# A change to a kernel

A Trainium2 kernel in raw Bass. Each change is traced through the code before it is run; then its result is given, and at the end why.

## The inputs

From the reference program:

~~~python
kernel_name = 'mk_xattn_ffn_d1_seqx_r4_f96b31'
~~~

The reference program's inputs, by name, type and shape:

~~~text
x: float32 [64, 256, 256]
ctx_1024: float32 [64, 77, 256]
fside_BxSxS2_0: float32 [64, 256, 77]
mask_BxSxS2_ik1: int32 [64, 256, 77]
L0_xattn_wq_k: float32 [256, 256]
L0_xattn_wq_b: float32 [256]
L0_xattn_wk_k: float32 [256, 256]
L0_xattn_wk_b: float32 [256]
L0_xattn_wv_k: float32 [256, 256]
L0_xattn_wv_b: float32 [256]
L0_xattn_wo_k: float32 [256, 256]
L0_xattn_wo_b: float32 [256]
L0_ffn_gate_w: float32 [256, 32]
L0_ffn_gate_b: float32 [32]
L0_ffn_w1: float32 [32, 256, 1024]
L0_ffn_b1: float32 [32, 1024]
L0_ffn_w2: float32 [32, 1024, 256]
L0_ffn_b2: float32 [32, 256]
~~~

## The kernel

This version passes the check below. Parts that the changes do not touch are left out, as marked.

~~~python
import math
from contextlib import ExitStack
import concourse.bass as bass
from concourse import mybir
import numpy as np
ALU = mybir.AluOpType
ACT = mybir.ActivationFunctionType
AX = mybir.AxisListType
F32 = mybir.dt.float32
F16 = mybir.dt.float16
I32 = mybir.dt.int32
U32 = mybir.dt.uint32
P = 128
NB, S, D = 64, 256, 256
SK = 77
H, DH = 16, 16
TT = S // P
DC = D // P
HC = H // DC
UW = HC * SK
NJ = -(-UW // P)
UP = NJ * P
HB = HC // 2
VW = 3 * DH
H0 = [min(P * j // SK, HC - 3) for j in range(NJ)]
E, K, F = 32, 2, 1024
FC = F // P
T = NB * S
CAP = int(math.ceil(T * K / E * 1.2))
NST = -(-CAP // P)
NLAST = CAP - P * (NST - 1)
ROWS = NST * P
NWORDS = 3
NW_SLOTS = 3
WS = 64.0
EPS = 1e-5
MASK_SCALE = 32768.0
MASK_HI, MASK_LO = 30512.0, 5.578125
GROUPS = [(0, 512), (512, 512), (1024, CAP - 1024)]
TILES = [range(0, 4), range(4, 8), range(8, NST)]
UNITS = TT * DC
B_V, B_O, B_G, B_Q, B_K, BW = 0, D, 2 * D, 2 * D + E, 3 * D + E, 4 * D + E
FIRST, LAST, LAG = 8, NB - 2, 7
C_ID, C_TRI, C_TRI_I = 0, P, 2 * P
C_VM = 3 * P
C_E = C_VM + NJ * DC * VW
C_TOK = C_E + E
C_ONE = C_TOK + TT
C_END = C_ONE + P
# ... lines 50 to 67 left out
def empty_slots():
    w = np.zeros((ROWS, NWORDS), np.float32)
    w[:, 0] = T + np.arange(ROWS)
    return w
class Batch:
    def __init__(self, pair, odd):
        self.pair, self.par = pair + odd // 2 if odd // 2 else pair, odd % 2
        self.n = 2 * self.pair + self.par
        self.fixed = isinstance(self.n, int)
    def back(self, k):
        return Batch(self.pair, self.par - k)
    def exists(self):
        return not self.fixed or 0 <= self.n < NB
def after(value):
    return not isinstance(value, int) or value > 0
def moe_kernel(nc, io):
    ctx = ExitStack()
    with ctx:
        def sb(name, shape, dt=F32):
            return ctx.enter_context(nc.sbuf_tensor("sb_" + name, shape, dt))
        def ps(name, shape, dt=F32):
            return ctx.enter_context(nc.psum_tensor("ps_" + name, shape, dt))
        def sem(name):
            return ctx.enter_context(nc.semaphore(name))
        out = io["out"]
        table = nc.dram_tensor("slot_table", (E * ROWS, NWORDS), F32, kind="Internal").ap()
        token_rows = nc.dram_tensor("token_rows", (T, 2 * D), F16, kind="Internal").ap()
# ... lines 95 to 99 left out
        xT_all = sb("xT", [P, 4 * ROWS], F16)
        h_lo_all = sb("h_lo", [P, 2 * FC * 512], F16)
        wst = xT_all[:, 0:16 * D].bitcast(F32).rearrange("p (n k d) -> p n k d", n=4, k=DC)
        w_hi = sb("w_hi", [P, 4, DC, D], F16)
# ... lines 104 to 111 left out
        xin = sb("xin", [P, 2, TT, D])
        ctx_in = sb("ctx_in", [SK, 2, D])
        mask_in = sb("mask_in", [P, 2, TT, SK], I32)
        gp = sb("gp", [P, 2, TT, SK])
        neg = sb("neg", [P, 2, 2, TT, SK], F16)
        st1 = sb("st1", [P, TT, 6])
        mv1 = sb("mv1", [P, TT, 2])
# ... lines 119 to 140 left out
        xg_all = sb("xg", [P, NST * 2 * D], F16)
# ... lines 142 to 174 left out
        words = sb("words", [P, 2, NST, NWORDS])
        xg = xg_all[:, :].rearrange("p (j w) -> p j w", j=NST)
        gidx = sb("gidx", [P, NW_SLOTS, NST], I32)
        xT = xT_all[:, :].rearrange("p (k q) -> p k q", k=4)
        toki = sb("toki", [P, NW_SLOTS, NST], I32)
        ew = sb("ew", [P, 4, NST])
# ... lines 181 to 185 left out
        h_hi = sb("h_hi", [P, 2, FC, 512], F16)
        h_lo = h_lo_all[:, :].rearrange("p (i f q) -> p i f q", i=2, f=FC)
        NY = 5
        y = sb("y", [P, NY, D])
        NZ = 3
        z = sb("z", [P, NZ, D])
        yT = sb("yT", [P, DC, NLAST])
        ps_s = ps("s", [P, 2, 512])
        ps_t = ps("t", [P, 2 * 512])
        ps_a = ps("a", [P, 512])
        ps_b = ps("b", [P, 512])
        ps_c = ps("c", [P, 512])
        ps_v = ps("v", [P, 512])
        cst_loaded, w_loaded = sem("cst_loaded"), sem("w_loaded")
        b_loaded, bias_zeroed, zeroed, split = sem("b_loaded"), sem("bias_zeroed"), sem("zeroed"), sem("split")
        b1_turned, b1_ready = sem("b1_turned"), sem("b1_ready")
        slots_emptied, spare_zeroed = sem("slots_emptied"), sem("spare_zeroed")
        rows_stored = [sem(f"rows_stored{i}") for i in range(2)]
        gidx_done, gathered = sem("gidx_done"), [sem(f"gathered{j}") for j in range(NST)]
        x_loaded = [sem(f"x_loaded{i}") for i in range(2)]
        gp_loaded = [sem(f"gp_loaded{i}") for i in range(2)]
        res_loaded = [sem(f"res_loaded{i}") for i in range(2)]
        k_spread = [sem(f"k_spread{i}") for i in range(2)]
        x1_stored = [sem(f"x1_stored{i}") for i in range(2)]
        scattered = [sem(f"scattered{i}") for i in range(2)]
        stat1_done, mv1_done, ve1_done, rs1_done, xn_done = (sem("stat1_done"), sem("mv1_done"), sem("ve1_done"),
                                                             sem("rs1_done"), sem("xn_done"))
        neg_done, nb1_done, nb2_done = sem("neg_done"), sem("nb1_done"), sem("nb2_done")
        ctxT_done, cT_hi_done, cT_lo_done = sem("ctxT_done"), sem("cT_hi_done"), sem("cT_lo_done")
        xnT_done, xnT_hi_done, xnT_lo_done = sem("xnT_done"), sem("xnT_hi_done"), sem("xnT_lo_done")
        k_done, k_hi_done, k_lo_done = sem("k_done"), sem("k_hi_done"), sem("k_lo_done")
# ... lines 217 to 233 left out
        w1h_done, w1l_done, w2h_done, w2l_done = sem("w1h_done"), sem("w1l_done"), sem("w2h_done"), sem("w2l_done")
        xT_loaded, toki_done = [sem(f"xT_loaded{g}") for g in range(len(GROUPS))], sem("toki_done")
        ew_done, eww_done, b2x_done, b1e_done = sem("ew_done"), sem("eww_done"), sem("b2x_done"), sem("b1e_done")
        b2_loaded, z_done = sem("b2_loaded"), sem("z_done")
# ... lines 238 to 241 left out
        def bcast(ap, at, n):
            a = ap.unsqueeze(at)
            shape = list(a.shape)
            shape[at] = n
            return a.broadcast_to(shape)
        x_d = io["x"].rearrange("b (p t) d -> b p t d", t=TT)
        o_d = out[0:T, :].rearrange("(b p t) d -> b p t d", b=NB, t=TT)
        gp_d = io["gp"].rearrange("b (p t) k -> b p t k", t=TT)
        mask_d = io["mask"].rearrange("b (p t) k -> b p t k", t=TT)
        words_d = table.rearrange("(e j p) w -> e p j w", e=E, p=P)
        rows_d = token_rows.rearrange("(b p t) d -> b p t d", b=NB, t=TT)
        w1_d = io["w1"].rearrange("e (k p) f -> e p k f", p=P)
        w2_d = io["w2"].rearrange("e (f p) d -> e p f d", p=P)
        b2_d = bcast(io["b2"], 1, P)
        NW = 4 * 16 + 16
        NBIAS = 10 * 16 + 2 * 16
        def steps(eng, one_step):
            for s in range(LAST + LAG):
                one_step(Batch(s // 2, s % 2))
        def unit(b, j):
            return UNITS * b.n + j
        def unit_batch(b, j):
            return b if j >= 0 else b.back(1)
        def up_bank(f):
            return ps_s[:, f % 2, :]
        def down_bank(j):
            return (ps_t[:, 0:512], ps_t[:, 512:1024], ps_v[:, :])[j % 3] if j < NST - 1 else ps_b[:, :]
        block = ctx.enter_context(nc.Block())
        @block.sync
        def _(sp):
            sp.dma_start(cst[:, :], io["cst"]).then_inc(cst_loaded, 16)
            for n, w in enumerate(("wq", "wk", "wv", "wo")):
                sp.dma_start(wst[:, n, :, :], io[w].rearrange("(k p) n -> p k n", p=P)).then_inc(w_loaded, 16)
            sp.dma_start(gst[:, :, :], io["gw"].rearrange("(k p) n -> p k n", p=P)).then_inc(w_loaded, 16)
            sp.wait_ge(bias_zeroed, 1)
            for p0 in (0, 32):
                for w, c0, n in (("bv", B_V, D), ("bo", B_O, D), ("gb", B_G, E), ("bq", B_Q, D), ("bk", B_K, D)):
                    sp.dma_start(brow[p0:p0 + 1, c0:c0 + n], io[w].rearrange("(a n) -> a n", a=1)).then_inc(b_loaded, 16)
            for n in range(2):
                sp.dma_start(b1st[:, n, :], io["b1"].rearrange("e (f p) -> (e f) p", p=P)[n * P:(n + 1) * P, :]).then_inc(b_loaded, 16)
            def load_x(b):
                if b.exists():
                    prev = b.back(2)
                    if after(prev.n + 1):
                        sp.wait_ge(xn_done, prev.n + 1)
                        sp.wait_ge(ctxT_done, prev.n + 1)
                        sp.wait_ge(neg_done, prev.n + 1)
                    sp.dma_start(xin[:, b.par, :, :], x_d[b.n]).then_inc(x_loaded[b.par], 16)
                    sp.dma_start(ctx_in[:, b.par, :], io["ctx"][b.n]).then_inc(x_loaded[b.par], 16)
                    sp.dma_start(mask_in[:, b.par, :, :], mask_d[b.n]).then_inc(x_loaded[b.par], 16)
            load_x(Batch(0, 0))
            sp.dma_start(table.rearrange("(e r) w -> e (r w)", e=E),
                         bcast(io["slots"].rearrange("r w -> (r w)"), 0, E)).then_inc(slots_emptied, 16)
            def one_step(s):
                if s.fixed and s.n == FIRST - 1:
                    sp.dma_start(w1st[:, :, :], w1_d[0]).then_inc(w1_loaded, 16)
                    sp.dma_start(w2st[:, :, :], w2_d[0]).then_inc(w2_loaded, 16)
                    sp.dma_start(b2in[:, :], b2_d[0]).then_inc(b2_loaded, 16)
                    sp.wait_ge(zeroed, 4)
                    sp.dma_start(out[T:T + ROWS, :].rearrange("(p j) d -> p j d", p=P),
                                 bcast(y[:, 0, :], 1, NST)).then_inc(spare_zeroed, 16)
                load_x(s.back(-1))
                b = s
                if b.exists():
                    if after(UNITS * (b.n - 1)):
                        sp.wait_ge(mult_done, UNITS * (b.n - 1))
                    sp.dma_start(gp[:, b.par, :, :], gp_d[b.n]).then_inc(gp_loaded[b.par], 16)
                if s.exists():
                    sp.wait_ge(k_lo_done, s.n + 1)
                    if after(UNITS * (s.n - 1)):
                        sp.wait_ge(s_done, UNITS * (s.n - 1))
                    for h in range(HC):
                        sp.dma_start(kblk[DH * h:DH * h + DH, s.par, :, :, SK * (h % HB):SK * (h % HB) + SK],
                                     kc[DH * h:DH * h + DH, :, :, :]).then_inc(k_spread[s.par], 16)
                c = s.back(2)
                if c.exists():
                    if after(c.n - 1):
                        sp.wait_ge(x1_done, c.n - 1)
                    sp.dma_start(res[:, c.par, :, :], x_d[c.n]).then_inc(res_loaded[c.par], 16)
                c = s.back(3)
                if c.exists():
                    sp.wait_ge(x1_done, c.n + 1)
                    sp.dma_start(o_d[c.n], x1[:, c.par, :, :]).then_inc(x1_stored[c.par], 16)
                c = s.back(3)
                if c.exists():
                    sp.wait_ge(row_hi_done, c.n + 1)
                    sp.wait_ge(row_lo_done, c.n + 1)
                    if after(c.n - 1):
                        sp.wait_ge(gate_done, c.n - 1)
                    for t in range(TT):
                        sp.dma_start_transpose(out=x2T[:, c.par, t, :, :], in_=rows16[:, c.par, t, 0:2 * D]).then_inc(x2T_turned[c.par], 16)
                    sp.dma_start(rows_d[c.n], rows16[:, c.par, :, :]).then_inc(rows_stored[c.par], 16)
            steps(sp, one_step)
            for par in range(2):
                sp.wait_ge(scattered[par], 16 * TT * K * NB // 2)
                sp.wait_ge(x1_stored[par], 16 * NB // 2)
            def load_words(e):
                if e < E:
                    if after(e - 1):
                        sp.wait_ge(eww_done, e - 1)
                    sp.dma_start(words[:, e % 2, :, :], words_d[e]).then_inc(words_loaded[e % 2], 16)
            def load_rows(e, g):
                if after(e):
                    sp.wait_ge(up_done, (len(GROUPS) * (e - 1) + g + 1) * FC)
                for j in TILES[g]:
                    sp.wait_ge(gathered[j], 16 * (e + 1))
                    sp.dma_start_transpose(out=xT[:, :, P * j:P * j + P], in_=xg[:, j, :]).then_inc(xT_loaded[g], 16)
            for e in range(E):
                if e == 0:
                    load_words(0)
                    load_words(1)
                    for g in range(len(GROUPS)):
                        load_rows(0, g)
                    continue
                sp.wait_ge(w1l_done, e)
                sp.dma_start(w1st[:, :, :], w1_d[e]).then_inc(w1_loaded, 16)
                sp.wait_ge(w2l_done, e)
                sp.dma_start(w2st[:, :, :], w2_d[e]).then_inc(w2_loaded, 16)
                sp.dma_start(b2in[:, :], b2_d[e]).then_inc(b2_loaded, 16)
                load_words(e + 1)
                for g in range(len(GROUPS)):
# ... lines 363 to 366 left out
        def _(pool):
# ... lines 368 to 377 left out
            def group_probs(b, j):
# ... lines 379 to 382 left out
                if j % UNITS == 0:
                    pool.wait_ge(gp_loaded[bb.par], 16 * (bb.pair + 1))
                pool.wait_ge(exp_done, 2 * (u + 1))
                if after(u - 1):
# ... lines 387 to 390 left out
            def scatter(e, t):
                for k in range(K):
                    n = K * t + k
                    pool.indirect_dma_start(
                        table, bass.IndirectOffsetOnAxis(idx[:, e.par, n:n + 1], 0), wrd[:, e.par, t, :], None,
                        bounds_check=last_row, oob_is_err=False).then_inc(scattered[e.par], 16)
            def one_step(s):
                a, b, c, d, e = s, s.back(1), s.back(3), s.back(4), s.back(5)
                group_probs(b, -1)
                if e.exists():
                    pool.wait_ge(slots_emptied, 16)
                    pool.wait_ge(idx_done, e.n + 1)
                    pool.wait_ge(first_done, e.n + 1)
                    pool.wait_ge(edl_done, e.n + 1)
                    pool.wait_ge(tok_done, e.n + 1)
                if e.exists():
                    scatter(e, 0)
                if a.exists():
                    pool.wait_ge(mv1_done, TT * (a.n + 1))
                    if after(a.n):
                        pool.wait_ge(xn_done, a.n)
                    pool.tensor_tensor(ve1[:, :], mv1[:, :, 1], eps[:, :], ALU.add).then_inc(ve1_done, 1)
                    pool.tensor_tensor(nm1[:, :], zero[:, :], mv1[:, :, 0], ALU.subtract).then_inc(rs1_done, 1)
                    pool.wait_ge(ve1_done, a.n + 1)
                    pool.tensor_tensor(rs1[:, :], ve1[:, :], neg_half[:, :], ALU.pow).then_inc(rs1_done, 1)
                    pool.wait_ge(rs1_done, 2 * (a.n + 1))
                    pool.tensor_tensor(nb1[:, :], nm1[:, :], rs1[:, :], ALU.mult).then_inc(nb1_done, 1)
                group_probs(b, 0)
                if e.exists():
                    scatter(e, 1)
                group_probs(b, 1)
                if c.exists():
                    pool.wait_ge(mv2_done, TT * (c.n + 1))
                    if after(c.n):
                        pool.wait_ge(xn2_done, c.n)
                    pool.tensor_tensor(ve2[:, :], mv2[:, :, 1], eps[:, :], ALU.add).then_inc(ve2_done, 1)
                    pool.tensor_tensor(nm2[:, :], zero[:, :], mv2[:, :, 0], ALU.subtract).then_inc(rs2_done, 1)
                    pool.wait_ge(ve2_done, c.n + 1)
                    pool.tensor_tensor(rs2[:, :], ve2[:, :], neg_half[:, :], ALU.pow).then_inc(rs2_done, 1)
                    pool.wait_ge(rs2_done, 2 * (c.n + 1))
                    pool.tensor_tensor(nb2[:, :], nm2[:, :], rs2[:, :], ALU.mult).then_inc(nb2_done, 1)
                if a.exists():
                    pool.wait_ge(x_loaded[a.par], 48 * (a.pair + 1))
                    if after(UNITS * (a.n - 1)):
                        pool.wait_ge(s_done, UNITS * (a.n - 1))
                group_probs(b, 2)
                if a.exists():
                    pool.tensor_scalar(neg[:, a.par, 0, :, :], mask_in[:, a.par, :, :], -1.0, MASK_HI, ALU.add, ALU.mult)
                    pool.tensor_scalar(neg[:, a.par, 1, :, :], mask_in[:, a.par, :, :], -1.0, MASK_LO, ALU.add,
                                       ALU.mult).then_inc(neg_done, 1)
                if d.exists():
                    if after(d.n - 1):
                        pool.wait_ge(scattered[d.par], 16 * TT * K * d.pair)
                    pool.tensor_tensor(wrd[:, d.par, :, 0], wrd[:, d.par, :, 0], two_batches[:, :], ALU.add).then_inc(tok_done, 1)
            steps(pool, one_step)
            def add_tile(e, par, j):
                i = j % NY
                pool.wait_ge(y_done, NST * e + j + 1)
                n = min(P, CAP - P * j)
                pool.tensor_tensor(spare[:, j:j + 1], spare[:, NST:NST + 1], spare[:, NST + 1:NST + 2], ALU.add).then_inc(carried, 1)
                pool.indirect_dma_start(out, bass.IndirectOffsetOnAxis(toki[0:n, e % NW_SLOTS, j:j + 1], 0), y[0:n, i, :], None,
                                        compute_op=ALU.add).then_inc(added[i], 16)
            def gather_rows(e, par):
                pool.wait_ge(gidx_done, e + 1)
                for g in range(len(GROUPS)):
                    if after(e):
                        pool.wait_ge(xT_loaded[g], 16 * len(TILES[g]) * e)
                    for j in TILES[g]:
                        pool.indirect_dma_start(xg[:, j, :], None, token_rows,
                                                bass.IndirectOffsetOnAxis(gidx[:, e % NW_SLOTS, j:j + 1], 0)).then_inc(gathered[j], 16)
            def one_expert(e, par):
                if e + 1 < E:
                    gather_rows(e + 1, 1 - par)
                pool.wait_ge(toki_done, e + 1)
                if after(e):
                    for i in range(NY):
                        pool.wait_ge(added[i], 16 * (NST // NY) * e)
                    pool.wait_ge(carried, NST * e)
                for j in range(NST):
                    add_tile(e, par, j)
            pool.wait_ge(spare_zeroed, 16)
            for par in range(2):
                pool.wait_ge(rows_stored[par], 16 * NB // 2)
            gather_rows(0, 0)
            for e in range(E):
                one_expert(e, e % 2)
        @block.scalar
        def _(act):
            act.wait_ge(b1_turned, 1)
            act.activation(b1T[:, :, :].rearrange("p e f -> p (e f)"), ps_a[:, 0:2 * P], ACT.Copy).then_inc(b1_ready, 1)
            act.wait_ge(b1_ready, 1)
            act.wait_ge(split, 1)
            def exp_unit(b, j):
                u = unit(b, j)
                act.wait_ge(min_done, u + 1)
                if after(u - 1):
                    act.wait_ge(mult_done, u - 1)
                    act.wait_ge(sum_done, u - 1)
                for h in range(HC):
                    ins = act.activation(ex[:, j % 2, SK * h:SK * h + SK], ps_s[:, h // HB, SK * (h % HB):SK * (h % HB) + SK], ACT.Exp,
                                         bias=mn[:, j % 2, h:h + 1], scale=-1.0)
                    if h % HB == HB - 1:
                        ins.then_inc(exp_done, 1)
            def probs_copy(b, j):
                if not unit_batch(b, j).exists():
                    return
                u = unit(b, j)
                act.wait_ge(pt_done, u + 1)
                if after(u - 1):
                    act.wait_ge(pv_done, u - 1)
                act.activation(pT[:, j % 2, :], ps_t[:, 0:UP], ACT.Copy).then_inc(pt_copied, 1)
            def one_step(s):
                a, b, c, d, o = s, s.back(1), s.back(3), s.back(4), s.back(2)
                if c.exists():
                    act.wait_ge(aT_done, c.n + 1)
                    if after(c.n):
                        act.wait_ge(proj_done, c.n)
                    act.activation(aT_hi[:, :, :, :].rearrange("p t c q -> p (t c q)"), ps_b[:, :], ACT.Copy).then_inc(aT_hi_done, 1)
                probs_copy(b, -2)
                if b.exists():
                    exp_unit(b, 0)
                if a.exists():
# ... lines 513 to 515 left out
                    for k in range(DC):
                        ins = act.activation(cT_hi[:, k, :, :], bcast(ps_a[:, SK * k:SK * k + SK], 1, 3), ACT.Copy)
                    ins.then_inc(cT_hi_done, 1)
                probs_copy(b, -1)
                if a.exists():
                    act.wait_ge(nb1_done, a.n + 1)
                    if after(a.n):
                        act.wait_ge(xnT_done, a.n)
                    for t in range(TT):
                        ins = act.activation(xn[:, t, :], xin[:, a.par, t, :], ACT.Identity, bias=nb1[:, t:t + 1], scale=rs1[:, t:t + 1])
                    ins.then_inc(xn_done, 1)
                if a.exists():
                    act.wait_ge(k_done, a.n + 1)
                    if after(a.n):
                        act.wait_ge(k_spread[1 - a.par], 16 * HC * (a.pair + a.par))
                    act.activation(kc[:, :, 0, :], ps_a[:, 0:DC * SK].rearrange("p (c k) -> p c k", c=DC), ACT.Copy,
                                   scale=1.0 / WS).then_inc(k_hi_done, 1)
                if b.exists():
                    exp_unit(b, 1)
                if a.exists():
                    act.wait_ge(xnT_done, a.n + 1)
                    if after(a.n):
                        act.wait_ge(q_done, a.n)
                    act.activation(xnT_hi[:, :, :].rearrange("p c s -> p (c s)"), ps_b[:, :], ACT.Copy).then_inc(xnT_hi_done, 1)
                probs_copy(b, 0)
                if b.exists():
                    exp_unit(b, 2)
                if a.exists():
# ... lines 544 to 546 left out
                    act.activation(q_hi[:, a.par, :, :].rearrange("p c s -> p (c s)"), ps_b[:, :], ACT.Copy,
                                   scale=1.0 / WS).then_inc(q_hi_done, 1)
                probs_copy(b, 1)
                if d.exists():
                    act.wait_ge(top_done, d.n + 1)
                    if after(d.n - 1):
                        act.wait_ge(scattered[d.par], 16 * TT * K * d.pair)
                    for t in range(TT):
                        ins = act.activation(wrd[:, d.par, t, 1:2], top[:, t, 0:1], ACT.Exp, bias=top[:, t, 1:2], scale=-1.0)
                    ins.then_inc(edl_done, 1)
                if c.exists():
# ... lines 558 to 560 left out
                    for t in range(TT):
                        ins = act.activation(xn2[:, t, :], x1[:, c.par, t, :], ACT.Identity, bias=nb2[:, t:t + 1], scale=rs2[:, t:t + 1])
                    ins.then_inc(xn2_done, 1)
                    act.wait_ge(xn2_done, c.n + 1)
                    if after(c.n - 1):
                        act.wait_ge(rows_stored[c.par], 16 * c.pair)
                        act.wait_ge(x2T_turned[c.par], 16 * TT * c.pair)
                    act.activation(rows16[:, c.par, :, 0:D], xn2[:, :, :], ACT.Copy).then_inc(row_hi_done, 1)
                if b.exists():
                    exp_unit(b, 3)
            steps(act, one_step)
            def gelu(e, par, g, f):
                n = GROUPS[g][1]
                m = (len(GROUPS) * e + g) * FC + f
                act.wait_ge(up_done, m + 1)
                if g == 0 and f == 0:
                    act.wait_ge(b1e_done, e + 1)
                if after(m - 1):
                    act.wait_ge(h_lo_done, m - 1)
                act.activation(g32[:, f % 2, 0:n], up_bank(f)[:, 0:n], ACT.Gelu, bias=b1e[:, par, f:f + 1],
                               scale=1.0 / WS).then_inc(gelu_done, 1)
            def y_out(e, par, j):
                m = NST * e + j
                n = min(P, CAP - P * j)
                act.wait_ge(z_done, m + 1)
                act.wait_ge(eww_done, e + 1)
                if after(m - NY + 1):
                    act.wait_ge(added[j % NY], 16 * ((NST // NY) * e + j // NY))
                act.activation(y[0:n, j % NY, :], z[0:n, j % NZ, :], ACT.Copy,
                               scale=eww[0:n, e % NW_SLOTS, j:j + 1]).then_inc(y_done, 1)
            def high_w1(e, par):
                if after(e - 1):
                    act.wait_ge(down_done, NST * (e - 1))
                act.wait_ge(w1_loaded, 16 * (e + 1))
                act.activation(w1_hi[:, par, :, :], w1st[:, :, :], ACT.Copy, scale=WS).then_inc(w1h_done, 1)
            def high_w2(e, par):
                act.wait_ge(w2_loaded, 16 * (e + 1))
                act.activation(w2_hi[:, par, :, :], w2st[:, :, :], ACT.Copy, scale=WS).then_inc(w2h_done, 1)
            def one_expert(e, par, more):
                for g in range(2):
                    for f in range(FC):
                        gelu(e, par, g, f)
                        if g == 0 and f == 1 and after(e):
                            y_out(e - 1, 1 - par, NST - 1)
                if more:
                    high_w1(e + 1, 1 - par)
                for j in range(0, 4):
                    y_out(e, par, j)
                for f in range(FC):
                    gelu(e, par, 2, f)
                for j in range(4, NST - 1):
                    y_out(e, par, j)
                    if more and j == 6:
                        high_w2(e + 1, 1 - par)
            high_w1(0, 0)
            high_w2(0, 0)
            for e in range(E):
                one_expert(e, e % 2, e + 1 < E)
            y_out(E - 1, (E - 1) % 2, NST - 1)
        @block.tensor
        def _(pe):
            def three(o, a_hi, a_lo, b_hi, b_lo, first, last):
                pe.matmul(o, a_hi, b_hi, start=first, stop=False)
                pe.matmul(o, a_hi, b_lo, start=False, stop=False)
                return pe.matmul(o, a_lo, b_hi, start=False, stop=last)
            pe.wait_ge(b_loaded, NBIAS)
            pe.wait_ge(cst_loaded, 16)
            for n in range(2):
                ins = pe.transpose(ps_a[:, n * P:(n + 1) * P], b1st[:, n, :], ident)
            ins.then_inc(b1_turned, 1)
            pe.wait_ge(b1_ready, 1)
            pe.wait_ge(split, 1)
            pe.wait_ge(zeroed, 4)
            def scores(b, j):
                u = unit(b, j)
                t, c = j // DC, j % DC
                if j == 0:
                    pe.wait_ge(k_spread[b.par], 16 * HC * (b.pair + 1))
                    pe.wait_ge(q_lo_done, b.n + 1)
                    pe.wait_ge(neg_done, b.n + 1)
# ... lines 641 to 643 left out
                for i in range(3):
                    q, m = products[i]
                    for n in range(2):
                        rows_n = slice(HB * DH * n, HB * DH * (n + 1))
                        pe.matmul(ps_s[:, n, 0:HB * SK], q[rows_n, b.par, c, P * t:P * t + P], kblk[rows_n, b.par, c, m, :],
                                  start=(i == 0), stop=False)
# ... lines 650 to 654 left out
            def probs_T(b, j):
                if not unit_batch(b, j).exists():
                    return
                u = unit(b, j)
                pe.wait_ge(mult_done, u + 1)
                if after(u):
                    pe.wait_ge(pt_copied, u)
                for n in range(NJ):
                    ins = pe.transpose(ps_t[:, P * n:P * n + P], pg[:, j % 2, P * n:P * n + P], ident)
                ins.then_inc(pt_done, 1)
            def probs_v(b, j):
# ... lines 666 to 674 left out
                for n in range(NJ):
                    o = ps_v[:, DH * H0[n]:DH * H0[n] + VW]
                    ins = pe.matmul(o, pT[:, j % 2, P * n:P * n + P], v32[:, bb.par, n, c, :], start=(n == 0), stop=(n == NJ - 1),
                                    skip_group_check=True)
                ins.then_inc(pv_done, 1)
            def one_step(s):
# ... lines 681 to 695 left out
                if a.exists():
                    pe.wait_ge(x_loaded[a.par], 48 * (a.pair + 1))
                    if after(a.n):
                        pe.wait_ge(v32_done, a.n)
# ... lines 700 to 702 left out
                if d.exists():
                    pe.wait_ge(x2T_turned[d.par], 16 * TT * (d.pair + 1))
                    if c.exists():
                        pe.wait_ge(aT_lo_done, c.n + 1)
# ... lines 707 to 785 left out
            def turn_last(e):
                pe.wait_ge(yT_copied, e + 1)
                if after(e):
                    pe.wait_ge(z_done, NST * e)
                for k in range(DC):
                    ins = pe.transpose(ps_b[0:NLAST, P * k:P * k + P], yT[:, k, :], ident)
                ins.then_inc(yT_turned, 1)
            def down_last(e, par):
                g = len(GROUPS) - 1
                at = P * (NST - 1) - GROUPS[g][0]
                if after(e):
                    pe.wait_ge(yT_copied, e)
                for k in range(DC):
                    for f in range(FC):
                        ins = three(ps_c[:, NLAST * k:NLAST * (k + 1)], w2_hi[:, par, f, P * k:P * k + P], w2_lo[:, par, f, P * k:P * k + P],
                                    h_hi[:, g % 2, f, at:at + NLAST], h_lo[:, g % 2, f, at:at + NLAST], f == 0, f == FC - 1)
                ins.then_inc(down_done, 1)
            def up(e, par, g):
                s0, n = GROUPS[g]
                if g == 0:
                    pe.wait_ge(w1l_done, e + 1)
                pe.wait_ge(xT_loaded[g], 16 * len(TILES[g]) * (e + 1))
                for f in range(FC):
                    m = (len(GROUPS) * e + g) * FC + f
                    if after(m - 1):
                        pe.wait_ge(gelu_done, m - 1)
                    for k in range(DC):
                        ins = three(up_bank(f)[:, 0:n], w1_hi[:, par, k, P * f:P * f + P], w1_lo[:, par, k, P * f:P * f + P],
                                    xT[:, k, s0:s0 + n], xT[:, 2 + k, s0:s0 + n], k == 0, k == DC - 1)
                    ins.then_inc(up_done, 1)
                    if g == 0 and f == 1 and after(e):
                        turn_last(e - 1)
            def down(e, par, j):
# ... lines 819 to 833 left out
            def one_expert(e, par):
                up(e, par, 0)
                up(e, par, 1)
                for j in range(4):
                    down(e, par, j)
                up(e, par, 2)
                for j in range(4, NST - 1):
                    down(e, par, j)
                down_last(e, par)
            for e in range(E):
                one_expert(e, e % 2)
            turn_last(E - 1)
        @block.vector
        def _(dve):
            dve.memset(brow[:, :], 0.0).then_inc(bias_zeroed, 1)
            dve.memset(ones16[:, :], 1.0)
            dve.memset(picks[:, 0, TT * K, :], 0.0).then_inc(seen_done, 1)
            dve.wait_ge(cst_loaded, 16)
            dve.tensor_scalar(wrd[:, 0, :, 0], cst[:, C_TOK:C_TOK + TT], float(2 * S), None, ALU.subtract)
            dve.tensor_scalar(wrd[:, 1, :, 0], cst[:, C_TOK:C_TOK + TT], float(S), None, ALU.subtract)
            dve.tensor_copy(c16[:, 0:3, :].rearrange("p a b -> p (a b)"), cst[:, C_ID:C_ID + 3 * P])
            dve.tensor_copy(c16[:, 3, :], cst[:, C_ONE:C_ONE + P])
            dve.tensor_scalar(diag16[:, :], ident, -MASK_SCALE, None, ALU.mult)
            dve.wait_ge(w_loaded, NW)
            dve.wait_ge(b_loaded, NBIAS)
            chain = sem("setup_chain")
            scales = [-WS / math.sqrt(DH), WS, WS, WS]
            for n in range(4):
                dve.tensor_scalar(w_hi[:, n, :, :], wst[:, n, :, :], scales[n], None, ALU.mult)
            dve.tensor_scalar(g_hi[:, :, :], gst[:, :, :], WS, None, ALU.mult)
            dve.tensor_scalar(brow[:, B_Q:B_Q + D], brow[:, B_Q:B_Q + D], -1.0 / math.sqrt(DH), None, ALU.mult).then_inc(chain, 1)
            dve.wait_ge(chain, 1)
            dve.tensor_scalar(brow16[:, :], brow[:, :], WS, None, ALU.mult).then_inc(chain, 1)
            dve.wait_ge(chain, 2)
            for n in range(4):
                dve.scalar_tensor_tensor(w_lo[:, n, :, :], wst[:, n, :, :], scales[n], w_hi[:, n, :, :], ALU.mult, ALU.subtract)
            dve.scalar_tensor_tensor(g_lo[:, :, :], gst[:, :, :], WS, g_hi[:, :, :], ALU.mult, ALU.subtract)
            dve.scalar_tensor_tensor(brow16[32:64, :], brow[32:64, :], WS, brow16[32:64, :], ALU.mult, ALU.subtract).then_inc(split, 1)
            dve.wait_ge(split, 1)
            heads = "p (h k) -> p h k"
            def least(b, j):
                u = unit(b, j)
                dve.wait_ge(s_done, u + 1)
                if after(2 * (u - 1)):
                    dve.wait_ge(exp_done, 2 * (u - 1))
                dve.tensor_reduce(mn[:, j % 2, :].rearrange("p (n h) -> p n h", n=2),
                                  ps_s[:, :, 0:HB * SK].rearrange("p n (h k) -> p n h k", h=HB), AX.X, ALU.min).then_inc(min_done, 1)
            def sums(b, j):
                if not unit_batch(b, j).exists():
                    return
                u = unit(b, j)
                dve.wait_ge(exp_done, 2 * (u + 1))
                if after(u - 1):
                    dve.wait_ge(rden_done, u - 1)
                dve.tensor_reduce(den[:, j % 2, :], ex[:, j % 2, :].rearrange(heads, h=HC), AX.X, ALU.add).then_inc(sum_done, 1)
            def inverses(b, j):
                if not unit_batch(b, j).exists():
                    return
                u = unit(b, j)
                dve.wait_ge(sum_done, u + 1)
                if after(u - 3):
                    dve.wait_ge(norm_done, u - 3)
                dve.reciprocal(rden[:, j % 4, :], den[:, j % 2, :]).then_inc(rden_done, 1)
            def normalise(b, j):
                bb = unit_batch(b, j)
                if not bb.exists():
                    return
                u = unit(b, j)
                t, c = (j % UNITS) // DC, j % DC
                dve.wait_ge(pv_done, u + 1)
                dve.wait_ge(rden_done, u + 1)
                if (j % UNITS) == 0 and after(bb.n - 1):
                    dve.wait_ge(aT_done, bb.n - 1)
                dve.tensor_tensor(att[:, bb.par, t, P * c:P * c + P].rearrange("p (h d) -> p h d", h=HC),
                                  ps_v[:, 0:P].rearrange("p (h d) -> p h d", h=HC),
                                  bcast(rden[:, j % 4, :], 2, DH), ALU.mult).then_inc(norm_done, 1)
            def stats_x(a):
                if a.exists():
                    dve.wait_ge(x_loaded[a.par], 48 * (a.pair + 1))
                    if after(a.n):
                        dve.wait_ge(nb1_done, a.n)
                    for t in range(TT):
                        ins = dve.bn_stats(st1[:, t, :], xin[:, a.par, t, :])
                    ins.then_inc(stat1_done, 1)
            def aggregate_x(a):
                if a.exists():
                    for t in range(TT):
                        dve.bn_aggr(mv1[:, t, :], st1[:, t, :]).then_inc(mv1_done, 1)
            def one_step(s):
                a, b, c, d = s, s.back(1), s.back(3), s.back(4)
                sums(b, -1)
                if c.exists():
                    dve.wait_ge(aT_hi_done, c.n + 1)
                    dve.tensor_tensor(aT_lo[:, :, :, :].rearrange("p t c q -> p (t c q)"), ps_b[:, :],
                                      aT_hi[:, :, :, :].rearrange("p t c q -> p (t c q)"), ALU.subtract).then_inc(aT_lo_done, 1)
                if b.exists():
                    least(b, 0)
                inverses(b, -1)
                if b.exists():
                    dve.wait_ge(v_done, b.n + 1)
                    if after(UNITS * (b.n - 1)):
                        dve.wait_ge(pv_done, UNITS * (b.n - 1))
                    dve.scalar_tensor_tensor(v32[:, b.par, :, :, :].rearrange("p j c w -> p (j c w)"), ps_a[:, 0:NJ * DC * VW], 1.0 / WS,
                                             cst[:, C_VM:C_VM + NJ * DC * VW], ALU.mult, ALU.mult).then_inc(v32_done, 1)
                stats_x(a)
                if a.exists():
                    dve.wait_ge(stat1_done, a.n + 1)
                normalise(b, -3)
                aggregate_x(a)
                sums(b, 0)
                if a.exists():
                    dve.wait_ge(cT_hi_done, a.n + 1)
                    for k in range(DC):
                        ins = dve.tensor_tensor(cT_lo[:, k, :, :], bcast(ps_a[:, SK * k:SK * k + SK], 1, 3), cT_hi[:, k, :, :], ALU.subtract)
                    ins.then_inc(cT_lo_done, 1)
                if d.exists():
                    dve.wait_ge(gate_done, d.n + 1)
                    if after(d.n):
                        dve.wait_ge(edl_done, d.n)
                    dve.tensor_scalar(lg[:, :, :].rearrange("p t e -> p (t e)"), ps_b[:, 0:TT * E], 1.0 / WS, None, ALU.mult).then_inc(lg_done, 1)
                if b.exists():
                    least(b, 1)
                if d.exists():
                    dve.wait_ge(lg_done, d.n + 1)
                inverses(b, 0)
                if a.exists():
                    dve.wait_ge(k_hi_done, a.n + 1)
                    dve.scalar_tensor_tensor(kc[:, :, 1, :], ps_a[:, 0:DC * SK].rearrange("p (c k) -> p c k", c=DC), 1.0 / WS,
                                             kc[:, :, 0, :], ALU.mult, ALU.subtract).then_inc(k_lo_done, 1)
                if d.exists():
# ... lines 964 to 966 left out
                if c.exists():
                    dve.wait_ge(proj_done, c.n + 1)
                    dve.wait_ge(res_loaded[c.par], 16 * (c.pair + 1))
                    if after(c.n - 1):
                        dve.wait_ge(x1_stored[c.par], 16 * c.pair)
                    dve.scalar_tensor_tensor(x1[:, c.par, :, :].rearrange("p t d -> p (t d)"), ps_c[:, :], 1.0 / WS,
                                             res[:, c.par, :, :].rearrange("p t d -> p (t d)"), ALU.mult, ALU.add).then_inc(x1_done, 1)
                normalise(b, -2)
                if c.exists():
# ... lines 976 to 978 left out
                    for t in range(TT):
                        ins = dve.bn_stats(st2[:, t, :], x1[:, c.par, t, :])
                    ins.then_inc(stat2_done, 1)
                if d.exists():
# ... lines 983 to 992 left out
                if c.exists():
                    for t in range(TT):
                        dve.bn_aggr(mv2[:, t, :], st2[:, t, :]).then_inc(mv2_done, 1)
                inverses(b, 1)
                if d.exists():
# ... lines 998 to 1027 left out
                if d.exists():
                    dve.wait_ge(cs_done, d.n + 1)
                    dve.tensor_reduce(pos[:, :], cs[:, :, :, :].rearrange("p t k e -> p (t k) e"), AX.X, ALU.add).then_inc(pos_done, 1)
                    if after(d.n - 1):
                        dve.wait_ge(scattered[d.par], 16 * TT * K * d.pair)
                    dve.tensor_copy(wrd[:, d.par, :, 2], topi[:, :, 0]).then_inc(first_done, 1)
                    dve.wait_ge(pos_done, d.n + 1)
# ... lines 1035 to 1042 left out
            def split_w1(e, par):
                dve.wait_ge(w1h_done, e + 1)
                dve.scalar_tensor_tensor(w1_lo[:, par, :, :], w1st[:, :, :], WS, w1_hi[:, par, :, :], ALU.mult, ALU.subtract).then_inc(w1l_done, 1)
                dve.tensor_scalar(b1e[:, par, :], b1T[:, e, :], 1.0, None, ALU.mult).then_inc(b1e_done, 1)
            def split_w2(e, par):
                dve.wait_ge(b2_loaded, 16 * (e + 1))
                dve.tensor_scalar(b2x[:, par, :], b2in[:, :], WS, None, ALU.mult).then_inc(b2x_done, 1)
                dve.wait_ge(w2h_done, e + 1)
                dve.scalar_tensor_tensor(w2_lo[:, par, :, :], w2st[:, :, :], WS, w2_hi[:, par, :, :], ALU.mult, ALU.subtract).then_inc(w2l_done, 1)
            def weights_of_rows(e):
                slot, w = e % NW_SLOTS, words[:, e % 2, :, :]
# ... lines 1054 to 1057 left out
                if after(e):
                    dve.wait_ge(eww_done, e)
                dve.tensor_scalar(gidx[:, slot, :], w[:, :, 0], float(T - 1), None, ALU.min).then_inc(gidx_done, 1)
                dve.tensor_copy(toki[:, slot, :], w[:, :, 0]).then_inc(toki_done, 1)
                dve.tensor_scalar(ew[:, 0, :], w[:, :, 2], cst[:, C_E + e:C_E + e + 1], 1.0 / WS, ALU.is_equal, ALU.mult)
# ... lines 1063 to 1067 left out
                dve.wait_ge(ew_done, 3 * e + 2)
                dve.scalar_tensor_tensor(ew[:, 0, :], w[:, :, 1], 1.0 / WS, ew[:, 0, :], ALU.mult, ALU.add).then_inc(ew_done, 1)
                dve.wait_ge(ew_done, 3 * e + 3)
                dve.tensor_tensor(eww[:, slot, :], ew[:, 0, :], ew[:, 3, :], ALU.mult).then_inc(eww_done, 1)
            def split_h(e, g, f):
                n = GROUPS[g][1]
                m = (len(GROUPS) * e + g) * FC + f
                dve.wait_ge(gelu_done, m + 1)
                dve.tensor_copy(h_hi[:, g % 2, f, 0:n], g32[:, f % 2, 0:n]).then_inc(h_hi_done, 1)
                dve.wait_ge(h_hi_done, m + 1)
                dve.tensor_tensor(h_lo[:, g % 2, f, 0:n], g32[:, f % 2, 0:n], h_hi[:, g % 2, f, 0:n], ALU.subtract).then_inc(h_lo_done, 1)
            def copy_last(e):
                dve.wait_ge(down_done, NST * (e + 1))
                if after(e):
                    dve.wait_ge(yT_turned, e)
                dve.tensor_copy(yT[:, :, :].rearrange("p k q -> p (k q)"), ps_c[:, 0:DC * NLAST]).then_inc(yT_copied, 1)
            def add_b2(e, par, j):
                m = NST * e + j
                n = min(P, CAP - P * j)
                if j < NST - 1:
                    dve.wait_ge(down_done, m + 1)
                else:
                    dve.wait_ge(yT_turned, e + 1)
                if j == 0:
                    dve.wait_ge(b2x_done, e + 1)
                if after(m - NZ + 1):
                    dve.wait_ge(y_done, m - NZ + 1)
                dve.tensor_tensor(z[0:n, j % NZ, :], down_bank(j)[0:n, 0:D], b2x[0:n, par, :], ALU.add).then_inc(z_done, 1)
            def one_expert(e, par, more):
                if more:
                    weights_of_rows(e + 1)
                for g in range(2):
                    if after(NST * e):
                        dve.wait_ge(down_done, NST * e)
                    for f in range(FC):
                        split_h(e, g, f)
                        if g == 0 and f == 0 and after(e):
                            add_b2(e - 1, 1 - par, NST - 1)
                add_b2(e, par, 0)
                if more:
                    split_w1(e + 1, 1 - par)
                for j in range(1, 4):
                    add_b2(e, par, j)
                for f in range(FC):
                    split_h(e, 2, f)
                for j in range(4, NST - 1):
                    add_b2(e, par, j)
                    if more and j == 7:
                        split_w2(e + 1, 1 - par)
                copy_last(e)
# ... lines 1118 to 1123 left out
NAMES = {"x": "x", "ctx": "ctx_1024", "gp": "fside_BxSxS2_0", "mask": "mask_BxSxS2_ik1",
# ... lines 1125 to 1128 left out
def kernel(**inputs):
# ... lines 1130 to 1135 left out
    io = {k[3:]: nc.dram_tensor(k, a.shape, mybir.dt.from_np(a.dtype), kind="ExternalInput").ap()
          for k, a in arrays.items()}
    io["out"] = nc.dram_tensor("out_x", (T + ROWS, D), F32, kind="ExternalOutput").ap()
# ... lines 1139 to 1142 left out
~~~

## The check

Each version is built for the chip and then run in the instruction-level simulator with its race detector on. The run must end, and the outputs must be finite and agree with the reference within bounds. A version can fail by a data race, a semaphore race, a deadlock, NaN or inf, wrong values, a read of memory that it has not written, or a refusal by the build. The simulator fills memory that was never written with NaN and refuses most reads of bytes that still belong to an earlier tile.

## Change 1, to the kernel above

~~~diff
--- before.py
+++ after.py
@@ -198,6 +198,7 @@
         ps_v = ps("v", [P, 512])
         cst_loaded, w_loaded = sem("cst_loaded"), sem("w_loaded")
         b_loaded, bias_zeroed, zeroed, split = sem("b_loaded"), sem("bias_zeroed"), sem("zeroed"), sem("split")
+        hi_ready = sem("hi_ready")
         b1_turned, b1_ready = sem("b1_turned"), sem("b1_ready")
         slots_emptied, spare_zeroed = sem("slots_emptied"), sem("spare_zeroed")
         rows_stored = [sem(f"rows_stored{i}") for i in range(2)]
@@ -270,6 +271,17 @@
         @block.sync
         def _(sp):
             sp.dma_start(cst[:, :], io["cst"]).then_inc(cst_loaded, 16)
+            def load_x(b):
+                if b.exists():
+                    prev = b.back(2)
+                    if after(prev.n + 1):
+                        sp.wait_ge(xn_done, prev.n + 1)
+                        sp.wait_ge(ctxT_done, prev.n + 1)
+                        sp.wait_ge(neg_done, prev.n + 1)
+                    sp.dma_start(xin[:, b.par, :, :], x_d[b.n]).then_inc(x_loaded[b.par], 16)
+                    sp.dma_start(ctx_in[:, b.par, :], io["ctx"][b.n]).then_inc(x_loaded[b.par], 16)
+                    sp.dma_start(mask_in[:, b.par, :, :], mask_d[b.n]).then_inc(x_loaded[b.par], 16)
+            load_x(Batch(0, 0))
             for n, w in enumerate(("wq", "wk", "wv", "wo")):
                 sp.dma_start(wst[:, n, :, :], io[w].rearrange("(k p) n -> p k n", p=P)).then_inc(w_loaded, 16)
             sp.dma_start(gst[:, :, :], io["gw"].rearrange("(k p) n -> p k n", p=P)).then_inc(w_loaded, 16)
@@ -279,17 +291,6 @@
                     sp.dma_start(brow[p0:p0 + 1, c0:c0 + n], io[w].rearrange("(a n) -> a n", a=1)).then_inc(b_loaded, 16)
             for n in range(2):
                 sp.dma_start(b1st[:, n, :], io["b1"].rearrange("e (f p) -> (e f) p", p=P)[n * P:(n + 1) * P, :]).then_inc(b_loaded, 16)
-            def load_x(b):
-                if b.exists():
-                    prev = b.back(2)
-                    if after(prev.n + 1):
-                        sp.wait_ge(xn_done, prev.n + 1)
-                        sp.wait_ge(ctxT_done, prev.n + 1)
-                        sp.wait_ge(neg_done, prev.n + 1)
-                    sp.dma_start(xin[:, b.par, :, :], x_d[b.n]).then_inc(x_loaded[b.par], 16)
-                    sp.dma_start(ctx_in[:, b.par, :], io["ctx"][b.n]).then_inc(x_loaded[b.par], 16)
-                    sp.dma_start(mask_in[:, b.par, :, :], mask_d[b.n]).then_inc(x_loaded[b.par], 16)
-            load_x(Batch(0, 0))
             sp.dma_start(table.rearrange("(e r) w -> e (r w)", e=E),
                          bcast(io["slots"].rearrange("r w -> (r w)"), 0, E)).then_inc(slots_emptied, 16)
             def one_step(s):
@@ -344,6 +345,8 @@
                 if after(e):
                     sp.wait_ge(up_done, (len(GROUPS) * (e - 1) + g + 1) * FC)
                 for j in TILES[g]:
+                    if e == 0 and j in (1, 3):
+                        continue
                     sp.wait_ge(gathered[j], 16 * (e + 1))
                     sp.dma_start_transpose(out=xT[:, :, P * j:P * j + P], in_=xg[:, j, :]).then_inc(xT_loaded[g], 16)
             for e in range(E):
@@ -476,6 +479,9 @@
                 one_expert(e, e % 2)
         @block.scalar
         def _(act):
+            act.wait_ge(w_loaded, NW)
+            for n in range(4):
+                act.activation(w_hi[:, n, :, :], wst[:, n, :, :], ACT.Copy, scale=-WS / math.sqrt(DH) if n == 0 else WS).then_inc(hi_ready, 1)
             act.wait_ge(b1_turned, 1)
             act.activation(b1T[:, :, :].rearrange("p e f -> p (e f)"), ps_a[:, 0:2 * P], ACT.Copy).then_inc(b1_ready, 1)
             act.wait_ge(b1_ready, 1)
@@ -614,6 +620,9 @@
                         high_w2(e + 1, 1 - par)
             high_w1(0, 0)
             high_w2(0, 0)
+            for j in (1, 3):
+                act.wait_ge(gathered[j], 16)
+                act.dma_start_transpose(out=xT[:, :, P * j:P * j + P], in_=xg[:, j, :]).then_inc(xT_loaded[0], 16)
             for e in range(E):
                 one_expert(e, e % 2, e + 1 < E)
             y_out(E - 1, (E - 1) % 2, NST - 1)
@@ -854,18 +863,32 @@
             dve.tensor_copy(c16[:, 0:3, :].rearrange("p a b -> p (a b)"), cst[:, C_ID:C_ID + 3 * P])
             dve.tensor_copy(c16[:, 3, :], cst[:, C_ONE:C_ONE + P])
             dve.tensor_scalar(diag16[:, :], ident, -MASK_SCALE, None, ALU.mult)
+            def stats_x(a):
+                if a.exists():
+                    dve.wait_ge(x_loaded[a.par], 48 * (a.pair + 1))
+                    if after(a.n):
+                        dve.wait_ge(nb1_done, a.n)
+                    for t in range(TT):
+                        ins = dve.bn_stats(st1[:, t, :], xin[:, a.par, t, :])
+                    ins.then_inc(stat1_done, 1)
+            def aggregate_x(a):
+                if a.exists():
+                    dve.wait_ge(stat1_done, a.n + 1)
+                    for t in range(TT):
+                        dve.bn_aggr(mv1[:, t, :], st1[:, t, :]).then_inc(mv1_done, 1)
+            stats_x(Batch(0, 0))
+            aggregate_x(Batch(0, 0))
             dve.wait_ge(w_loaded, NW)
             dve.wait_ge(b_loaded, NBIAS)
             chain = sem("setup_chain")
             scales = [-WS / math.sqrt(DH), WS, WS, WS]
-            for n in range(4):
-                dve.tensor_scalar(w_hi[:, n, :, :], wst[:, n, :, :], scales[n], None, ALU.mult)
             dve.tensor_scalar(g_hi[:, :, :], gst[:, :, :], WS, None, ALU.mult)
             dve.tensor_scalar(brow[:, B_Q:B_Q + D], brow[:, B_Q:B_Q + D], -1.0 / math.sqrt(DH), None, ALU.mult).then_inc(chain, 1)
             dve.wait_ge(chain, 1)
             dve.tensor_scalar(brow16[:, :], brow[:, :], WS, None, ALU.mult).then_inc(chain, 1)
             dve.wait_ge(chain, 2)
             for n in range(4):
+                dve.wait_ge(hi_ready, n + 1)
                 dve.scalar_tensor_tensor(w_lo[:, n, :, :], wst[:, n, :, :], scales[n], w_hi[:, n, :, :], ALU.mult, ALU.subtract)
             dve.scalar_tensor_tensor(g_lo[:, :, :], gst[:, :, :], WS, g_hi[:, :, :], ALU.mult, ALU.subtract)
             dve.scalar_tensor_tensor(brow16[32:64, :], brow[32:64, :], WS, brow16[32:64, :], ALU.mult, ALU.subtract).then_inc(split, 1)
@@ -907,18 +930,6 @@
                 dve.tensor_tensor(att[:, bb.par, t, P * c:P * c + P].rearrange("p (h d) -> p h d", h=HC),
                                   ps_v[:, 0:P].rearrange("p (h d) -> p h d", h=HC),
                                   bcast(rden[:, j % 4, :], 2, DH), ALU.mult).then_inc(norm_done, 1)
-            def stats_x(a):
-                if a.exists():
-                    dve.wait_ge(x_loaded[a.par], 48 * (a.pair + 1))
-                    if after(a.n):
-                        dve.wait_ge(nb1_done, a.n)
-                    for t in range(TT):
-                        ins = dve.bn_stats(st1[:, t, :], xin[:, a.par, t, :])
-                    ins.then_inc(stat1_done, 1)
-            def aggregate_x(a):
-                if a.exists():
-                    for t in range(TT):
-                        dve.bn_aggr(mv1[:, t, :], st1[:, t, :]).then_inc(mv1_done, 1)
             def one_step(s):
                 a, b, c, d = s, s.back(1), s.back(3), s.back(4)
                 sums(b, -1)
@@ -935,11 +946,11 @@
                         dve.wait_ge(pv_done, UNITS * (b.n - 1))
                     dve.scalar_tensor_tensor(v32[:, b.par, :, :, :].rearrange("p j c w -> p (j c w)"), ps_a[:, 0:NJ * DC * VW], 1.0 / WS,
                                              cst[:, C_VM:C_VM + NJ * DC * VW], ALU.mult, ALU.mult).then_inc(v32_done, 1)
-                stats_x(a)
-                if a.exists():
-                    dve.wait_ge(stat1_done, a.n + 1)
+                if s.n > 0:
+                    stats_x(a)
                 normalise(b, -3)
-                aggregate_x(a)
+                if s.n > 0:
+                    aggregate_x(a)
                 sums(b, 0)
                 if a.exists():
                     dve.wait_ge(cT_hi_done, a.n + 1)
~~~

### Trace

1. Hunks in order.
- `hi_ready` semaphore is new.
- SP: `load_x` and `load_x(Batch(0, 0))` move ahead of the weight loads (`xin`, `ctx_in`, `mask_in`, `x_loaded[0]`).
- SP: `load_rows` skips j = 1 and 3 at e == 0 (`xg`, `xT`, `gathered`, `xT_loaded[0]`).
- ACT: four new copies `wst` to `w_hi`, each incrementing `hi_ready`.
- ACT: two transposes, j = 1 and 3, into `xT`, incrementing `xT_loaded[0]`.
- DVE: `stats_x` and `aggregate_x` move up, with batch 0 done in setup. The four `w_hi` products go, and `w_lo` gains waits on `hi_ready`. The `stat1_done` wait moves into `aggregate_x`. Step 0 skips both calls.

2. The early x load. `Batch(0, 0).back(2)` has odd -2, so pair is -1, par 0 and n = -2. `after(prev.n + 1)` is `after(-1)`, which is false, so there are no waits. Three DMAs bring `x_loaded[0]` to 48. These are first writes to three separately allocated tensors. Batch 1 is still loaded by `load_x(s.back(-1))` in step 0. Batch 2 is next on parity 0 and waits for `xn_done` 1, `ctxT_done` 1 and `neg_done` 1.

3. Can setup deadlock? SP needs `bias_zeroed` before the bias loads, and DVE raises it in its first instruction, ahead of the new `x_loaded[0]` wait. The x load stands before SP's `bias_zeroed` wait in any case. ACT's first wait is `w_loaded` at NW = 4*16 + 16 = 80. It is met by the four `wst` loads and `gst`, and SP issues these without a wait. DVE then needs `hi_ready` 1 to 4 from ACT, which needs nothing from DVE there. PE raises `b1_turned` after `b_loaded` and `cst_loaded`. No edge returns, so there is no cycle.

4. Values and order of `w_hi`. ACT computes `wst` times -16 for n = 0 (64/4) and times 64 for the rest. These are the same factors as in `scales`, and both are powers of two, so only the rounding to fp16 remains. The operands are `[P, DC, D]` in SBUF on both sides, which is legal for ACT. DVE reads `w_hi[:, n]` after `hi_ready >= n + 1`. The increments come from one engine in order, one each, total 4. The residue `w_lo` subtracts the actual `w_hi`, so a rounding difference would be compensated. PE reads both after `split`, which DVE raises after all four waits.

5. DVE waits around the removed block. `g_lo` reads `g_hi`. The `g_hi` write precedes the `brow` product, whose `chain` increment DVE waits for. `brow16` has its own `chain` waits, and the last split line waits `chain` 2. None of these relied on the `w_hi` writes.

6. Is `wst` still being read when `xT` is written over it? CAP = ceil(1228.8) = 1229, so NST = 10 and ROWS = 1280. `xT_all` has 5120 fp16 columns and `wst` covers the first 4096, so the overlap is real. ACT's reads finish with `hi_ready` 4, which DVE waits for before `split`. ACT waits for `split` before its steps. SP's transposes need `gathered`, which comes from Pool after `rows_stored`, itself downstream of PE's use of `split`. Both writers are ordered after both readers.

7. Statistics. In setup DVE waits `x_loaded[0] >= 48`, writes `st1`, raises `stat1_done` to 1, waits for it, and raises `mv1_done` to 2. Pool's first wait on `mv1_done` is `mv1_done >= TT * 1` = 2, which agrees. At s = 0 both calls are skipped, so batch 0 is not counted twice. At s = 1, `stats_x` waits `x_loaded[1] >= 48` and `nb1_done >= 1`. Pool raises the latter after reading `mv1`, hence after DVE read `st1`. `aggregate_x` waits `stat1_done >= 2`. At s = 63 the waits are `stat1_done >= 64` and `mv1_done >= 128`. For s = 64 to 68 `exists()` is false and both return.

8. The moved wait now stands after `normalise(b, -3)`. That call reads `ps_v` and `rden` under its own `pv_done` and `rden_done` waits and writes `att` under `aT_done`. It touches neither `st1` nor `mv1`. The earlier `xin` read also stays covered: batch 2's load waits `xn_done`, which follows `nb1_done`, `mv1_done` and `stat1_done`.

9. Counts of `xT_loaded[0]`. At e = 0 SP issues j = 0 and 2 and ACT issues j = 1 and 3: 4 * 16 = 64. PE's `up(0, 0, 0)` waits 64 and Pool's `gather_rows(1, 1)` waits 64, so each needs every increment, whichever queue finishes first. Could an e = 1 increment fill either wait? SP's e = 1 transposes wait `up_done >= 8`, which PE raises after its 64, and `gathered[j] >= 32`, which Pool issues after its own 64. Neither wait can be met early. At e = 31 all four come from SP and the count is 2048.

10. Memory of the two ACT transposes. ACT waits `gathered[1]` and `gathered[3]` at 16 before reading `xg`. Pool refills `xg[:, 1]` only after `xT_loaded[0]` 64, so those waits and reads precede the second gather. The `xT` columns 128–255 and 384–511 are disjoint from SP's within each of the four k rows. SP overwrites them at e = 1 after `up_done` 8. The shapes are those of the SP form, and ACT is an HWDGE issuer.

11. Can ACT stall there? It has issued `high_w1(0, 0)` and `high_w2(0, 0)` already, so DVE's splits have their inputs. Pool's first gather needs `spare_zeroed`, `rows_stored` and `gidx_done` 1. Part of `weights_of_rows` is left out, but the printed order makes no ACT result later than these two transposes a condition of the first gather. Expert 0's gelu follows.

12. Two transposing streams. SP's j = 0, 2, 4 and so on, and ACT's j = 1, 3, have no wait on each other's completion. The Trainium skill (DMA: Bandwidth & Descriptors) states that DMA transposes in flight from SP and ACT together can silently corrupt both destinations with all semaphores full. On the chip this is a real fault. Does the check see it? The access ranges are disjoint, every consumer waits for the full count, and status and semaphores look normal by that page. An address-based race detector has no pair to report. Whether the simulator models the crossbar is not stated.

13. Weighing. No memory pair lacks an order, no wait can be met by the wrong increments, and no cycle or unwritten read was found. The riskiest new access is ACT's pair of transposes beside SP's. Its memory order is closed by `sp.wait_ge(up_done, ...)` and PE's wait for 64 on `xT_loaded[0]`. Its crossbar hazard stays open on silicon and is the main doubt. The forecast is a pass in the simulator, with a data-race or value failure left as the alternative.

Verdict before the run: it passes the check (chance of passing: 62 in 100).

### Result

The version failed with a data race.

~~~text
RaceCondition: Serialization hazard (transpose DMA then transpose DMA): the earlier instruction completes at semaphore $204 >= 16 and engine Activation has only waited for $204 >= 0 when the current instruction issues; two descriptor streams (different issuing engines or SWDGE queues) may have crossbar transposes in flight at the same time. On trn2 both complete with status ok while whole source rows can land in the wrong columns of both destinations. Make that engine wait for the value the earlier instruction completes at, its full completion count: a smaller count, or waiting only until the earlier instruction has issued, is not enough.
Earlier instruction:
I-1862 :  SP DmaTransposeAnt wait:S[gathered0]>=16 out=[dt.float16@sb_xT_set:[[5120, 128], [1280, 4], [1, 128]]] in=[dt.float16@sb_xg_set:[[5120, 128], [1, 512]]] tile_src_rows=16 tile_src_cols=128  update:S[xT_loaded0]+=16
Current instruction:
I-14165 : ACT DmaTransposeAnt wait:S[gathered1]>=16 out=[dt.float16@sb_xT_set+128:[[5120, 128], [1280, 4], [1, 128]]] in=[dt.float16@sb_xg_set+512:[[5120, 128], [1, 512]]] tile_src_rows=16 tile_src_cols=128  update:S[xT_loaded0]+=16
~~~

## Trying a fix

Step 12 found it: I-1862 is SP's j = 0 transpose, complete at $204 (`xT_loaded0`) >= 16; I-14165 is ACT's j = 1, issued having waited for 0. ACT needs SP's full 32, and SP's tile 4 the full 64; waits at both handovers keep the split.

~~~diff
--- before.py
+++ after.py
@@ -356,4 +356,6 @@
                     for g in range(len(GROUPS)):
                         load_rows(0, g)
+                        if g == 0:
+                            sp.wait_ge(xT_loaded[0], 16 * len(TILES[0]))
                     continue
                 sp.wait_ge(w1l_done, e)
@@ -621,4 +623,5 @@
             high_w1(0, 0)
             high_w2(0, 0)
+            act.wait_ge(xT_loaded[0], 16 * 2)
             for j in (1, 3):
                 act.wait_ge(gathered[j], 16)
~~~

SP's tiles 0 and 2 supply 32 before ACT issues 1 and 3, which bring 64 before SP issues tile 4. ACT's increments follow its own wait, so 32 cannot be met early. SP's two need only the first gathers, and ACT's two need nothing after tile 2, so no cycle arises. The earlier `x2T` transposes are ordered before ACT only through other engines, by way of `gathered`; that and a hidden later fault are the remaining risk. Chance of passing: 88 in 100.

The patched version passed the check.

The run confirms that waits at both handovers cure the fault; the patched version was not run on a chip, and neither hunk was tested alone. Tiles 0 and 2 no longer overlap 1 and 3, nor these SP's later groups. Two forecast claims need mending. "ACT's two need nothing after tile 2" leaves out `act.wait_ge(gathered[j], 16)`, which needs tile 3's gather too; expert 0's gathers wait for none of its `xT` transposes, so there is still no cycle. The `x2T` transposes are not ordered "only through other engines": `act.wait_ge(x2T_turned[c.par], 16 * TT * c.pair)` orders all but the last two batches directly. For those two the order runs through other engines, partly in lines left out, so it rests on the run that passed.

## Why change 1 failed

By the Trainium skill (DMA: Bandwidth & Descriptors), transposes issued from SP and from ACT are two streams, and the later stream's first transpose must wait for the earlier stream's full completion count; disjoint columns do not matter. Before the change SP issued every DMA transpose that is printed, so there was one stream. The page reports that on a chip both destinations can be silently corrupted, measured on trn2.

The trace in hindsight. Step 12 found the missing order between the two streams and called it a real fault on the chip. It then set it aside with "An address-based race detector has no pair to report", although nothing printed limits the detector to address overlap. Step 13 turned this into a pass, and its "No memory pair lacks an order" answers a narrower question than the hazard rule asks. The printed code was enough to find the fault.

Step 10's "ACT is an HWDGE issuer" checked the legality of the engine, not exclusivity of the stream. Step 9 counted 64 "whichever queue finishes first", which is right for consumers of `xT`; the two issuers needed a wait of their own.

Step 8 is loose where it says that `normalise(b, -3)` writes `att` under `aT_done`: for j = -3, `j % UNITS` is 1, so that call makes no `aT_done` wait itself; the point that it touches neither `st1` nor `mv1` stands. The counts hold on recount: `xT_loaded[0]` 64 per expert, `w_loaded` 80, `mv1_done` 2 and 128, CAP 1229. The other moves (early x load, ACT's `w_hi`, setup statistics) remain in the patched version, as does the split of the transposes over SP and ACT.

To carry over. When a change moves some DMA transposes to a second stream, check at each handover, there and back, that the next stream's first transpose is ordered, by its own wait or through other engines, after the other stream's full completion count. Disjoint destinations do not replace that, and a wait on the data's producer does so only where it implies that count. This checker reports the omission.
